# A change to a kernel

A Trainium2 kernel in raw Bass. Each change is traced through the code before it is run; then its result is given, and at the end why.

## The inputs

From the reference program:

~~~python
kernel_name = 'mk_conv_seq_d2_conv_nchw128_r4_8f1e76'
~~~

The reference program's inputs, by name, type and shape:

~~~text
x: float32 [8, 32, 32, 32]
L0_conv_ln1_g: float32 [32]
L0_conv_ln1_b: float32 [32]
L0_conv_scale: float32 [1]
L0_conv_q1: float32 [32, 32, 1, 1]
L0_conv_q3: float32 [32, 32, 3, 3]
L0_conv_k1: float32 [32, 32, 1, 1]
L0_conv_k3: float32 [32, 32, 3, 3]
L0_conv_v1: float32 [32, 32, 1, 1]
L0_conv_v3: float32 [32, 32, 3, 3]
L0_conv_o_w: float32 [32, 32, 1, 1]
L0_conv_ln2_g: float32 [32]
L0_conv_ln2_b: float32 [32]
L0_conv_g1: float32 [64, 32, 1, 1]
L0_conv_g3: float32 [64, 64, 3, 3]
L0_conv_i1: float32 [64, 32, 1, 1]
L0_conv_i3: float32 [64, 64, 3, 3]
L0_conv_r1: float32 [32, 64, 1, 1]
L1_conv_conv1_w: float32 [32, 32, 3, 3]
L1_conv_conv1_b: float32 [32]
L1_conv_conv2_w: float32 [32, 32, 3, 3]
L1_conv_conv2_b: float32 [32]
L1_conv_mask_w: float32 [32, 32, 3, 3]
L1_conv_mask_b: float32 [32]
L1_conv_q_w: float32 [32, 32, 1, 1]
L1_conv_q_b: float32 [32]
L1_conv_k_w: float32 [32, 32, 1, 1]
L1_conv_k_b: float32 [32]
L1_conv_v_w: float32 [32, 32, 1, 1]
L1_conv_v_b: float32 [32]
~~~

## The kernel

This version passes the check below. Parts that the changes do not touch are left out, as marked.

~~~python
from contextlib import ExitStack
import concourse.bass as bass
from concourse import mybir
F32 = mybir.dt.float32
BF16 = mybir.dt.bfloat16
ALU = mybir.AluOpType
ACT = mybir.ActivationFunctionType
AX = mybir.AxisListType
P = 128
B, C, H, W = 8, 32, 32, 32
PAIRS = B // 2
R = P // C
RH = H // R
BLK = RH * W
PW = W + 2
PLANE = (H + 2) * W
D = 4
EC = 64
# ... lines 19 to 23 left out
KEYS = KH * KW
TA, TB = RH // TH, W // TW
UNITS = 2 * TA * TB
UPB = UNITS // 2
KSLOT = 64
GI_BANKS = (1, 3, 2, 0)
K_EQ, K_HEAD, K_SELJ, K_AVG, K_ID, K_WIN = 0, 32, 160, 164, 292, 420
K_END = K_WIN + UPB * KEYS
V_BC1, V_BC2, V_BM, V_BQ, V_BK, V_BV, V_SCALE, V_LN, V_OW = 0, 1, 2, 3, 4, 5, 6, 7, 7 + 4 * W
V_END = V_OW + D * C
WD = W // D
SLOTS = D + 3
I_MEAN, I_SHIFT, I_MOMENT, I_WAIT, I_BLOCK_VAR, I_VAR, I_RSTD = range(7)
class Signal:
    def __init__(self, sem, per_pair, start):
        counts = [per_pair] * PAIRS if isinstance(per_pair, int) else per_pair
        self.sem, self.counts, self.start = sem, counts, start
# ... lines 41 to 43 left out
    def before(self, pair):
        return self.at(pair, 0)
    def done(self, pair):
        return self.at(pair, self.counts[pair])
def build(nc, x, shape_consts, vectors, w1_qkv, w3_qkv, w1_gi, w3_gi, conv_w, l1_qkv, r1_t, out):
    with ExitStack() as ctx:
        def sb(name, shape, dt=F32):
            return ctx.enter_context(nc.sbuf_tensor(name, shape, dt))
# ... lines 52 to 54 left out
        def signal(name, per_pair, start=0):
            signals.append(Signal(sem(name), per_pair, start))
            return signals[-1]
        ps = ctx.enter_context(nc.psum_tensor("ps", [P, 8, BANK], F32))
# ... lines 59 to 68 left out
        w_bd = sb("w_bd", [P, 3, P])
        w_r1 = sb("w_r1", [P, 2, C])
        ident_bf = sb("ident_bf", [P, P], BF16)
        win_bf = sb("win_bf", [P, UPB * KEYS], BF16)
        inv_scale = sb("inv_scale", [P, 1])
        half_bm = sb("half_bm", [P, 1])
        ones = sb("ones", [P, 2 * BLK])
        neg_half = sb("neg_half", [P, 2 * RH])
        x_norm = sb("x_norm", [P, 2, BLK])
        x_res = sb("x_res", [P, 2, BLK])
        x1 = sb("x1", [P, 2, BLK])
        x2 = sb("x2", [P, 2, BLK])
        out_s = sb("out_s", [P, 2, BLK])
        ln1_out = sb("ln1_out", [P, SLOTS, 2, RH * WD])
        ln2_out = sb("ln2_out", [P, 2, BLK])
# ... lines 84 to 90 stand in the diff
        ln_c, ln_d, ln_q = [[sb(f"{t}_{n}", [P, 2 * RH, W]) for n in (1, 2)] for t in ("ln_c", "ln_d", "ln_q")]
        ln_s = [sb(f"ln_s_{n}", [P, 4, 2 * RH]) for n in (1, 2)]
        qk_t = sb("qk_t", [P, 2, BANK])
        v4 = sb("v4", [P, 2, BLK])
        sc_m = sb("sc_m", [P, 2 * D, C])
        sc_d = sb("sc_d", [P, 2 * D])
        sm = sb("sm", [P, 4, 2 * D])
        mix_p = sb("mix_p", [P, 2, D, C])
        mix_s = sb("mix_s", [P, 2, C])
        mix = sb("mix", [P, 2, R, C])
        gate = sb("gate", [P, 4, BANK])
        gi = sb("gi", [P, 2, BANK])
        hn = sb("hn", [P, 2, BLK])
        hc = sb("hc", [P, 2, BLK])
        st6 = sb("st6", [P, 2, 6])
# ... lines 106 to 109 left out
        omm = sb("omm", [P, 2 * BLK])
        xm = sb("xm", [P, 2, RH + 2, PW])
        q_bd = sb("q_bd", [P, UNITS, R, TH * TW])
        k_h = sb("k_h", [P, 2, RH + 2, PW])
        xw = sb("xw", [P, UNITS, KEYS])
        v_t = sb("v_t", [P, UNITS // 2, P])
        prob = sb("prob", [P, UNITS, KSLOT])
        wsm = sb("wsm", [P, 3, UNITS])
        p_t = sb("p_t", [P, UNITS // 2 * R, 2, TH * TW])
        out1 = sb("out1", [P, 2 * BLK])
        res = sb("res", [P, 2 * BLK])
        pv = sb("pv", [P, 2 * BLK])
        dif = sb("dif", [P, 2 * BLK])
        table_in = sb("table_in", [P, 1])
        s_consts, s_vec = sem("shape_consts_loaded"), sem("vectors_loaded")
# ... lines 125 to 136 stand in the diff
        g_qkt_sb = signal("qkt_in_sbuf", 2)
        g_v4 = signal("v4_in_psum", 1, start=1)
        g_v4_sb = signal("v4_in_sbuf", 1)
        g_gram = signal("gram_in_psum", 1, start=1)
        g_score = signal("score_steps", 11)
        g_rep = signal("scores_by_head", 1)
        g_pexp = signal("head_exp", 1)
        g_y = signal("attn_out_in_psum", 1, start=1)
        g_x1 = signal("x1_done", 1)
        g_i = signal("gate_info_in_psum", 4, start=1)
        g_gelu = signal("gelu_done", 4)
        g_gi = signal("gated", 4, start=1)
        g_r1 = signal("r1_in_psum", 1, start=1)
        g_x2 = signal("x2_done", 1, start=1)
        g_xw = signal("key_windows", 2 * TA)
# ... lines 152 to 189 left out
            return 2 if early else 5
        def mask_bank(early):
            return 3 if early else 6
        def conv2_bank(early):
            return 1 if early else 7
        def flat(t):
            return t.rearrange("p i m -> p (i m)")
        def plane(t):
            return t[:, :, :].rearrange("p i (y x) -> p i y x", x=W)
        def shift_copies(copy, src, planes, s, row_blocks):
            cut_left, cut_right = max(1 - s, 0), max(s - 1, 0)
            n = W - cut_left - cut_right
            for r in row_blocks:
                ins = copy(plane(planes)[C * s:C * s + C, :, 1 + RH * r:1 + RH * r + RH, cut_left:cut_left + n],
# ... lines 204 to 219 stand in the diff
            def load(dst, loaded, pair):
                sp.dma_start(flat(dst[:, :, :]).unsqueeze(1), x_dram[:, bass.ts(pair, 1), :])\
                  .then_inc(loaded.sem, 16)
            load(x_norm, g_xn, 0)
            sp.dma_start(vec[:, :], vectors).then_inc(s_vec, 16)
            sp.dma_start(w1b[:, :], w1_gi).then_inc(s_w, 16)
            sp.dma_start(w3b[:, :, :, :], w3_gi).then_inc(s_w, 16)
            sp.wait_ge(s_zero_bd, 3)
            sp.dma_start(w_conv[0:3 * C, :, :, :], conv_w).then_inc(s_diag, 16)
            for r in range(R):
                sp.dma_start(w_bd[C * r:C * r + C, :, C * r:C * r + C], l1_qkv).then_inc(s_diag, 16)
            for h in range(2):
                sp.dma_start(w_r1[EC * h:EC * h + EC, h, :], r1_t).then_inc(s_diag, 16)
            for g in signals:
# ... lines 234 to 243 stand in the diff
                sp.dma_start(xm[0:P - C, :, RH + 1, :], xm[C:P, :, 1, :]).then_inc(g_halo.sem, 16)
            def store(pair):
                sp.wait_ge(g_fin.sem, g_fin.done(pair))
                sp.dma_start(out_dram[:, bass.ts(pair, 1), :], flat(out_s[:, :, :]).unsqueeze(1))\
                  .then_inc(g_out.sem, 16)
            def load_norm(pair):
                sp.wait_ge(g_ln[0].sem, g_ln[0].at(pair - 1, 2))
                load(x_norm, g_xn, pair)
            def load_res(pair):
                if not is_first(pair):
                    sp.wait_ge(g_x1.sem, g_x1.done(pair - 1))
                load(x_res, g_x, pair)
            def step(pair, norm):
                if norm:
# ... lines 258 to 260 left out
                if norm:
                    ln1_planes(pair + 3)
                store(pair)
            load_norm(1)
            sp.wait_ge(s_zero, Z_LN1)
            ln1_planes(0)
            load_res(0)
            ln1_planes(1)
            load_norm(2)
            load_res(1)
            ln1_planes(2)
            step(0, True)
            step(PAIRS - 3, False)
            but_last, last = PAIRS - 2, PAIRS - 1
# ... lines 275 to 278 left out
            sp.wait_ge(g_out.sem, g_out.done(last))
        @block.gpsimd
        def _(pool):
            nc.gpsimd.memset(neg_half[:, :], -0.5).then_inc(s_zero, 1)
            nc.gpsimd.memset(ones[:, :], 1.0).then_inc(s_zero, 1)
            def clear(t, done=s_zero):
                nc.gpsimd.memset(t[:], 0.0).then_inc(done, 1)
            def rstd(n, pair):
                g, rs = g_ln[n], g_rs[n]
# ... lines 288 to 294 left out
            def scaled_weights(pair):
                pool.wait_ge(g_inr.sem, g_inr.done(pair))
                pool.wait_ge(g_c2.sem, g_c2.before(pair))
# ... lines 298 to 302 left out
            def residual(pair):
                g = g_res
                pool.wait_ge(g_xm.sem, g_xm.at(pair, 1))
                pool.wait_ge(g_fin.sem, g_fin.before(pair))
# ... lines 307 to 312 left out
                pool.wait_ge(g.sem, g.at(pair, 3))
                nc.gpsimd.tensor_tensor(res[:, :], res[:, :], dif[:, :], ALU.subtract).then_inc(g.sem, 1)
            def final(pair):
                g = g_fin
                pool.wait_ge(g_pv_sb.sem, g_pv_sb.done(pair))
                nc.gpsimd.tensor_tensor(dif[:, :], pv[:, :], omm[:, :], ALU.mult).then_inc(g.sem, 1)
                pool.wait_ge(g.sem, g.at(pair, 1))
                pool.wait_ge(g_out.sem, g_out.before(pair))
                nc.gpsimd.tensor_tensor(flat(out_s[:, :, :]), dif[:, :], res[:, :], ALU.add).then_inc(g.sem, 1)
            def step(pair, norm):
                residual(pair)
                if norm:
                    rstd(0, pair + 3)
                rstd(1, pair + 2)
# ... lines 327 to 338 stand in the diff
            clear(prob, s_late)
            clear(p_t, s_late)
            rstd(1, 0)
            rstd(0, 2)
            pool.wait_ge(s_diag, 16 * (1 + R + 2))
            rstd(1, 1)
            inorm_rstd(0)
            scaled_weights(0)
            step(0, True)
            step(PAIRS - 3, False)
            but_last, last = PAIRS - 2, PAIRS - 1
            residual(but_last)
            inorm_rstd(last)
            scaled_weights(last)
            final(but_last)
            residual(last)
        @block.scalar
        def _(act):
            act.dma_start(w1a[:, :], w1_qkv).then_inc(s_w, 16)
            act.dma_start(w3a[:, :, :, :], w3_qkv).then_inc(s_w, 16)
            act.dma_start(kc[:, :], shape_consts).then_inc(s_consts, 16)
            def squares(n, pair):
                g, sq = g_ln[n], g_sq[n]
                act.wait_ge(g.sem, g.at(pair, 2))
                nc.scalar.activation(ln_q[n][:, :, :], ln_c[n][:, :, :], ACT.Square).then_inc(sq.sem, 1)
            def act_copy(o, i):
# ... lines 365 to 375 stand in the diff
                act.wait_ge(g_qkt.sem, g_qkt.at(pair, i + 1))
                act.wait_ge(g_gram.sem, g_gram.before(pair))
                nc.scalar.activation(qk_t[:, i, :], ps[:, i, :], ACT.Copy).then_inc(g_qkt_sb.sem, 1)
            def v4_evac(pair):
                act.wait_ge(g_v4.sem, g_v4.done(pair))
                act.wait_ge(g_y.sem, g_y.before(pair))
                nc.scalar.activation(v4[:, :, :].rearrange("p i m -> p (i m)"), ps[:, 2, :], ACT.Copy)\
                  .then_inc(g_v4_sb.sem, 1)
            def load_exp_table():
                nc.scalar.activation(table_in[:, :], vec[:, V_SCALE:V_SCALE + 1], ACT.Exp)
            def head_exp(pair):
                act.wait_ge(g_score.sem, g_score.at(pair, 5))
                nc.scalar.activation(sm[:, 2, :], sm[:, 1, :], ACT.Exp).then_inc(g_pexp.sem, 1)
            def gelu(pair, n):
                act.wait_ge(g_i.sem, g_i.at(pair, n + 1))
                act.wait_ge(g_gi.sem, g_gi.before(pair))
                nc.scalar.activation(gate[EC:P, n, :], ps[0:EC, GI_BANKS[n], :], ACT.Gelu).then_inc(g_gelu.sem, 1)
            def conv1_evac(pair, early=False):
                act.wait_ge(g_in.sem, g_in.at(pair, 1))
                act.wait_ge(g_act.sem, g_act.before(pair))
                nc.scalar.activation(hc[:, :, :].rearrange("p i m -> p (i m)"), ps[:, conv1_bank(early), :],
                                     ACT.Identity, bias=vec[:, V_BC1:V_BC1 + 1]).then_inc(g_c1_sb.sem, 1)
            def tanh_mask(pair, early=False):
                act.wait_ge(g_mk.sem, g_mk.done(pair))
                act.wait_ge(g_xm.sem, g_xm.before(pair))
                act.wait_ge(g_res.sem, g_res.before(pair))
                nc.scalar.activation(th[:, :], ps[:, mask_bank(early), :], ACT.Tanh, bias=half_bm[:, 0:1], scale=0.5)\
                  .then_inc(g_th.sem, 1)
            def out1_evac(pair, early=False):
                act.wait_ge(g_c2.sem, g_c2.done(pair))
                act.wait_ge(g_res.sem, g_res.before(pair))
# ... lines 407 to 409 left out
            def q_evac(pair):
                act.wait_ge(g_q.sem, g_q.done(pair))
                act.wait_ge(g_s.sem, g_s.before(pair))
                for r in range(R // 2):
# ... lines 414 to 417 left out
            def k_evac(pair):
                act.wait_ge(g_k.sem, g_k.done(pair))
                for i in range(2):
                    nc.scalar.activation(k_h[:, i, :, :].rearrange("p y x -> p (y x)"),
                                         ps[:, 5 + i, 0:(RH + 2) * PW], ACT.Identity,
                                         bias=vec[:, V_BK:V_BK + 1]).then_inc(g_k_sb.sem, 1)
            def key_windows(pair):
                act.wait_ge(g_halo.sem, g_halo.done(pair))
                act.wait_ge(g_v.sem, g_v.before(pair))
                for ia in range(2 * TA):
                    i, a = ia // TA, ia % TA
                    for b in range(TB):
                        ins = nc.scalar.activation(
                            xw[:, TB * ia + b, :].rearrange("p (y x) -> p y x", x=KW),
                            xm[:, i, TH * a:TH * a + KH, TW * b:TW * b + KW], ACT.Copy)
                    ins.then_inc(g_xw.sem, 1)
# ... lines 434 to 438 left out
            def probs_t(pair):
                act.wait_ge(g_pv.sem, g_pv.before(pair))
                for t in range(2):
                    act.wait_ge(g_t.sem, g_t.at(pair, t + 1))
                    for h in range(2):
                        rows = slice(KSLOT * h, KSLOT * h + KSLOT)
                        nc.scalar.activation(p_t[rows, 4 * R * t:4 * R * t + 4 * R, h, :],
                                             ps[rows, (7, 4)[t], :].rearrange("p (q m) -> p q m", m=TH * TW),
                                             ACT.Copy).then_inc(g_t_sb.sem, 1)
            def pv_evac(pair):
                act.wait_ge(g_pv.sem, g_pv.done(pair))
                act.wait_ge(g_fin.sem, g_fin.before(pair))
                nc.scalar.activation(pv[:, :], ps[:, 5, :], ACT.Identity, bias=vec[:, V_BV:V_BV + 1])\
                  .then_inc(g_pv_sb.sem, 1)
            def ln1_planes(pair):
                planes("ln1", ln1_out, sh_ln1, g_ln[0], g_v4, pair)
            def ln2_planes(pair):
                planes("ln2", ln2_out, sh_ln2, g_ln[1], g_i, pair)
            def x2_planes(pair):
                planes("x2", x2, sh_x2, g_x2, g_c1, pair)
            def in_planes(pair):
                planes("in", act_c, sh_in, g_lr, g_c2, pair)
            def step(pair, norm):
# ... lines 462 to 467 left out
                v4_evac(pair + 2)
# ... lines 469 to 478 left out
                gelu(pair + 1, 0)
                gelu(pair + 1, 1)
                if norm:
                    ln1_planes(pair + 3)
                gelu(pair + 1, 2)
                gelu(pair + 1, 3)
                probs_t(pair)
                x2_planes(pair + 1)
                pv_evac(pair)
            act.wait_ge(s_vec, 16)
            load_exp_table()
            squares(0, 0)
            act.wait_ge(s_zero, Z_LN1)
            ln1_planes(0)
# ... lines 493 to 501 stand in the diff
            act.wait_ge(s_zero, Z_PADS)
            ln2_planes(0)
            v4_evac(1)
            head_exp(1)
            squares(0, 2)
            gelu(0, 0)
            gelu(0, 1)
            gelu(0, 2)
            gelu(0, 3)
# ... lines 511 to 517 stand in the diff
            load_exp_table()
            squares(1, last)
            conv1_evac(but_last)
            in_planes(but_last)
            ln2_planes(last)
            tanh_mask(but_last)
            out1_evac(but_last)
            gelu(last, 0)
            gelu(last, 1)
            q_evac(but_last)
            k_evac(but_last)
            gelu(last, 2)
            gelu(last, 3)
            key_windows(but_last)
            x2_planes(last)
            window_exp(but_last)
            conv1_evac(last, True)
            in_planes(last)
            tanh_mask(last, True)
            probs_t(but_last)
            pv_evac(but_last)
            q_evac(last)
            k_evac(last)
            key_windows(last)
            window_exp(last)
            out1_evac(last, True)
            probs_t(last)
        @block.vector
        def _(dve):
# ... lines 547 to 552 stand in the diff
                qk_f = ps[:, 0, 0:12 * C].rearrange("p (d m y o) -> p d m y o", d=2, m=2, o=C)
                for d in range(2):
                    nc.vector.tensor_copy(w_qk[:, :, d, :, :].rearrange("p y m o -> p m y o"), qk_f[:, d])\
                      .then_inc(s_wready, 1)
                nc.vector.tensor_copy(w_v[:, :, :], ps[:, 2, 0:3 * C].rearrange("p (y o) -> p y o", o=C))\
                  .then_inc(s_wready, 1)
            def other_constants():
                dve.wait_ge(s_fold, 2)
                gi_f = ps[0:3 * C, 1, 0:6 * EC].rearrange("p (m y o) -> p m y o", m=2, o=EC)
                nc.vector.tensor_copy(w_gi[:, :, :, :].rearrange("p y m o -> p m y o"), gi_f).then_inc(s_wready, 1)
                nc.vector.reciprocal(inv_scale[:, :], vec[:, V_SCALE:V_SCALE + 1]).then_inc(s_wready, 1)
                nc.vector.tensor_scalar(half_bm[:, :], vec[:, V_BM:V_BM + 1], 0.5, None, ALU.mult)\
                  .then_inc(s_wready, 1)
                dve.wait_ge(s_consts, 16)
                nc.vector.tensor_copy(ident_bf[:, :], kc[:, K_ID:K_ID + P]).then_inc(s_wready, 1)
                nc.vector.tensor_copy(win_bf[:, :], kc[:, K_WIN:K_END]).then_inc(s_wready, 1)
                dve.wait_ge(s_wready, W_ALL)
            def clear(*buffers):
                for t in buffers:
                    nc.vector.memset(t[:], 0.0).then_inc(s_late, 1)
            def ln_per_row(n, k):
                return ln_s[n][:, k, :].unsqueeze(2).broadcast_to([P, 2 * RH, W])
            def ln_per_col(k):
                return vec[:, V_LN + W * k:V_LN + W * k + W].unsqueeze(1).broadcast_to([P, 2 * RH, W])
            def ln_center(n, src, pair):
                g = g_ln[n]
                x3 = src.rearrange("p i (y x) -> p (i y) x", x=W)
                nc.vector.reduce_sum(ln_s[n][:, 0, :], x3, AX.X).then_inc(g.sem, 1)
                dve.wait_ge(g.sem, g.at(pair, 1))
                nc.vector.scalar_tensor_tensor(out=ln_c[n][:, :, :], in0=ln_per_row(n, 0), scalar=1.0 / W, in1=x3,
# ... lines 583 to 586 left out
            def ln_var(n, pair):
                g, sq = g_ln[n], g_sq[n]
# ... lines 589 to 591 left out
                nc.vector.tensor_scalar(ln_s[n][:, 2, :], ln_s[n][:, 1, :], 1.0 / W, EPS, ALU.mult, ALU.add)\
                  .then_inc(g.sem, 1)
            def ln_apply(n, dst, name, pair):
                g, rs = g_ln[n], g_rs[n]
                dve.wait_ge(rs.sem, rs.done(pair))
                nc.vector.tensor_tensor(ln_d[n][:, :, :], ln_d[n][:, :, :], ln_per_row(n, 3), ALU.mult)\
                  .then_inc(g.sem, 1)
                dve.wait_ge(g.sem, g.at(pair, 6))
                planes_read(name, pair)
                by_col, centered = ln_per_col(2 * n + 1), ln_d[n][:, :, :]
                if n == 0:
                    to = dst[:, 1:1 + D, :, :].rearrange("p d i (y x) -> p d (i y) x", x=WD)
                    by_col, centered = [t.rearrange("p y (x d) -> p d y x", d=D) for t in (by_col, centered)]
                else:
                    to = dst[:, :, :].rearrange("p i (y x) -> p (i y) x", x=W)
                nc.vector.tensor_tensor(to, by_col, centered, ALU.subtract).then_inc(g.sem, 1)
            def ln1_neighbours(pair):
                g = g_ln[0]
                dve.wait_ge(g.sem, g.at(pair, 7))
                rows = ln1_out[:, :, :, :].rearrange("p d i (y x) -> p d (i y) x", x=WD)
                nc.vector.tensor_copy(rows[:, 0, :, 1:WD], rows[:, D, :, 0:WD - 1]).then_inc(g.sem, 1)
                nc.vector.tensor_copy(rows[:, D + 1:SLOTS, :, 0:WD - 1], rows[:, 1:SLOTS - D, :, 1:WD])\
                  .then_inc(g.sem, 1)
            def planes_read(name, pair):
                for engine, g in planes_by[name].items():
                    if engine != "dve":
# ... lines 618 to 628 stand in the diff
                dve.wait_ge(g_xn.sem, g_xn.done(pair))
                ln_center(0, x_norm[:, :, :], pair)
            def ln1_apply(pair):
                ln_apply(0, ln1_out, "ln1", pair)
                ln1_neighbours(pair)
                planes("ln1", ln1_out, sh_ln1, g_ln[0], g_v4, pair)
            sm3 = [sm[:, k, :].rearrange("p (i e) -> p i e", e=D) for k in range(3)]
            def per_image(col):
                return sm[:, 3, col:col + 2].unsqueeze(2).broadcast_to([P, 2, D])
            def head_scores(pair):
                g = g_score
                dve.wait_ge(g_gram.sem, g_gram.done(pair))
                eq = kc[:, K_EQ:K_EQ + C].unsqueeze(1).broadcast_to([P, 2 * D, C])
                nc.vector.tensor_tensor(sc_m[:, :, :], ps[:, 3, 0:2 * P].rearrange("p (e c) -> p e c", c=C),
                                        eq, ALU.mult).then_inc(g.sem, 1)
                dve.wait_ge(g.sem, g.at(pair, 1))
                nc.vector.reduce_sum(sc_d[:, :], sc_m[:, :, :], AX.X).then_inc(g.sem, 1)
            def head_max(pair):
                g = g_score
                dve.wait_ge(g_rep.sem, g_rep.done(pair))
                nc.vector.tensor_scalar(sm[:, 0, :], ps[:, 3, 2 * P:2 * P + 2 * D], inv_scale[:, 0:1], None,
# ... lines 650 to 654 left out
            def head_mix(pair):
# ... lines 656 to 663 left out
                for i in range(2):
                    p_b = sm[:, 0, D * i:D * i + D].unsqueeze(2).broadcast_to([P, D, C])
                    ow = vec[:, V_OW:V_OW + D * C].rearrange("p (e o) -> p e o", o=C)
# ... lines 667 to 672 left out
                sel = kc[:, K_SELJ:K_SELJ + R].unsqueeze(2).broadcast_to([P, R, C])
                for i in range(2):
                    mul = nc.vector.tensor_tensor(mix[:, i, :, :], sel,
                                                  mix_s[:, i, :].unsqueeze(1).broadcast_to([P, R, C]), ALU.mult)
# ... lines 677 to 684 left out
            def ln2_apply(pair):
                ln_apply(1, ln2_out, "ln2", pair)
                planes("ln2", ln2_out, sh_ln2, g_ln[1], g_i, pair)
            def gated(pair, n):
                dve.wait_ge(g_gelu.sem, g_gelu.at(pair, n + 1))
                dve.wait_ge(g_r1.sem, g_r1.before(pair))
                nc.vector.tensor_tensor(gi[EC * (n % 2):EC * (n % 2) + EC, n // 2, :], ps[EC:P, GI_BANKS[n], :],
                                        gate[EC:P, n, :], ALU.mult).then_inc(g_gi.sem, 1)
            def x2_sum(pair):
                dve.wait_ge(g_r1.sem, g_r1.done(pair))
                dve.wait_ge(g_res.sem, g_res.before(pair))
# ... lines 696 to 698 left out
            def inorm(pair, early=False):
                g = g_in
                dve.wait_ge(g_c1.sem, g_c1.done(pair))
                dve.wait_ge(g_avg.sem, g_avg.before(pair))
                for i in range(2):
                    ins = nc.vector.bn_stats(st6[:, i, :], ps[:, conv1_bank(early), BLK * i:BLK * i + BLK])
                ins.then_inc(g.sem, 1)
                dve.wait_ge(g.sem, g.at(pair, 1))
                nc.vector.memset(inorm_v[:, I_WAIT, :], 0.0)
                for i in range(2):
                    ins = nc.vector.bn_aggr(st[:, i, :], st6[:, i, :])
                ins.then_inc(g.sem, 1)
# ... lines 711 to 713 left out
            def inorm_mean(pair, early=False):
# ... lines 715 to 723 left out
                for i in range(2):
                    shift = inorm_v[:, I_SHIFT, i:i + 1]
                    ins = nc.vector.scalar_tensor_tensor(
                        out=inorm_v[:, I_MOMENT, i:i + 1], in0=shift, scalar=shift,
                        in1=inorm_v[:, I_BLOCK_VAR, i:i + 1], op0=ALU.mult, op1=ALU.add)
                ins.then_inc(g.sem, 1)
            def center(pair):
                dve.wait_ge(g_c1_sb.sem, g_c1_sb.done(pair))
                dve.wait_ge(g_in.sem, g_in.at(pair, 5))
                dve.wait_ge(g_lr.sem, g_lr.before(pair))
                for i in range(2):
                    ins = nc.vector.tensor_scalar(hn[:, i, :], hc[:, i, :], inorm_v[:, I_MEAN, i:i + 1], None,
                                                  ALU.subtract)
                ins.then_inc(g_act.sem, 1)
# ... lines 738 to 740 left out
            def lrelu(pair):
                dve.wait_ge(g_c2.sem, g_c2.before(pair))
# ... lines 743 to 747 left out
            def in_planes(pair):
                planes("in", act_c, sh_in, g_lr, g_c2, pair)
            def scaled_act(pair):
                dve.wait_ge(g_inr.sem, g_inr.done(pair))
                dve.wait_ge(g_lr.sem, g_lr.done(pair))
                dve.wait_ge(g_xm.sem, g_xm.before(pair))
                for i in range(2):
                    ins = nc.vector.tensor_scalar(act_in[:, i, :], act_c[:, i, :], inorm_v[:, I_RSTD, i:i + 1], None,
                                                  ALU.mult)
                ins.then_inc(g_sc.sem, 1)
            def masked(pair):
# ... lines 759 to 762 left out
                dve.wait_ge(g_v.sem, g_v.before(pair))
                nc.vector.tensor_tensor(xm[:, :, 1:1 + RH, 1:1 + W],
                                        msk[:, :].rearrange("p (i y x) -> p i y x", i=2, x=W),
                                        act_in[:, :, :].rearrange("p i (y x) -> p i y x", x=W), ALU.mult)\
                  .then_inc(g_xm.sem, 1)
            def q_evac(pair):
                dve.wait_ge(g_q.sem, g_q.done(pair))
                dve.wait_ge(g_s.sem, g_s.before(pair))
                for r in range(R // 2, R):
# ... lines 772 to 775 left out
            def v_evac(pair):
                dve.wait_ge(g_v.sem, g_v.done(pair))
                dve.wait_ge(g_pv.sem, g_pv.before(pair))
# ... lines 779 to 781 left out
            def window_softmax(pair):
                g = g_sm
                dve.wait_ge(g_t.sem, g_t.before(pair))
# ... lines 785 to 804 left out
            def final(pair):
                g = g_fin
                dve.wait_ge(g_fin.sem, g_fin.before(pair))
# ... lines 808 to 812 left out
                dve.wait_ge(g_out.sem, g_out.before(pair))
                nc.vector.tensor_tensor(flat(out_s[:, :, :]), dif[:, :], res[:, :], ALU.add).then_inc(g.sem, 1)
            def x2_all(pair):
                x2_sum(pair)
                planes("x2", x2, sh_x2, g_x2, g_c1, pair)
            def step(pair, norm):
# ... lines 819 to 839 left out
                window_probs(pair)
                if norm:
                    ln1_apply(pair + 3)
                gated(pair + 1, 0)
                gated(pair + 1, 1)
                gated(pair + 1, 2)
                gated(pair + 1, 3)
                x2_all(pair + 1)
            ln1_center(0)
            ln_var(0, 0)
            dve.wait_ge(s_zero_bd, 6)
            folded_qkv()
            dve.wait_ge(s_zero, Z_LN1)
            ln1_apply(0)
# ... lines 854 to 866 stand in the diff
            ln2_apply(0)
            head_scores(1)
            head_max(1)
# ... lines 870 to 876 stand in the diff
            gated(0, 3)
            x2_all(0)
            ln1_apply(2)
            step(0, True)
            step(PAIRS - 3, False)
            but_last, last = PAIRS - 2, PAIRS - 1
            ln2_center(last)
            ln_var(1, last)
            inorm(but_last)
            inorm_mean(but_last)
            center(but_last)
            variance(but_last)
            lrelu(but_last)
            in_planes(but_last)
# ... lines 891 to 916 left out
        def _(pe):
# ... lines 918 to 925 left out
            for s in range(3):
                mm = nc.tensor.matmul(ps[C * s:C * s + C, 2, 0:3 * C], w1a[:, 2 * C:3 * C], w3a[:, s, 2, :],
                                      start=True, stop=True)
            mm.then_inc(s_fold, 1)
            for m in range(2):
                for s in range(3):
                    mm = nc.tensor.matmul(ps[C * s:C * s + C, 1, 3 * EC * m:3 * EC * m + 3 * EC],
                                          w1b[:, C * m:C * m + C], w3b[:, s, m, :], start=True, stop=True)
            mm.then_inc(s_fold, 1)
            def block_conv(planes, bank, weight):
                for dy in range(3):
                    for r in range(R):
                        mm = nc.tensor.matmul(ps[C * r:C * r + C, bank, :], weight(dy),
                                              plane(planes)[:, :, RH * r + dy:RH * r + dy + RH, 0:W],
                                              start=(dy == 0), stop=(dy == 2))
                return mm
            def planes_ready(name, pair):
                for g in planes_by[name].values():
                    pe.wait_ge(g.sem, g.done(pair))
            def qk(pair, i, halves=(0, 1)):
                planes_ready("ln1", pair)
                if i == 1 and not is_first(pair):
                    pe.wait_ge(g_x2.sem, g_x2.before(pair - 1))
                for h in halves:
                    for d in range(0, D, 2):
                        to = ps[:, i, 2 * P * h:2 * P * h + 2 * P]\
# ... lines 952 to 958 stand in the diff
                    mm.then_inc(g_qkt.sem, 1)
            def v_by_head(pair):
# ... lines 961 to 967 stand in the diff
                if not is_first(pair):
                    pe.wait_ge(g_x1.sem, g_x1.done(pair - 1))
                for i in range(2):
                    pe.wait_ge(g_qkt_sb.sem, g_qkt_sb.at(pair, i + 1))
                    t = qk_t[:, i, :].rearrange("p (h m k) -> p h m k", h=2, m=2)
                    for h in range(2):
                        mm = nc.tensor.matmul(ps[:, 3, P * i:P * i + P], t[:, h, 1, :], t[:, h, 0, :],
                                              start=(h == 0), stop=(h == 1))
                mm.then_inc(g_gram.sem, 1)
            def by_head(pair):
                pe.wait_ge(g_score.sem, g_score.at(pair, 2))
                nc.tensor.matmul(ps[:, 3, 2 * P:2 * P + 2 * D], kc[:, K_HEAD:K_HEAD + P], sc_d[:, :],
                                 start=True, stop=True).then_inc(g_rep.sem, 1)
            def attn_out(pair):
                pe.wait_ge(g_score.sem, g_score.done(pair))
                pe.wait_ge(g_v4_sb.sem, g_v4_sb.done(pair))
                for i in range(2):
                    mm = nc.tensor.matmul(ps[:, 3, BLK * i:BLK * i + BLK],
                                          mix[:, i, :, :].rearrange("p j o -> p (j o)"), v4[:, i, :],
                                          start=True, stop=True)
                mm.then_inc(g_y.sem, 1)
# ... lines 989 to 992 left out
            def gate_info(pair, i):
                xs = plane(sh_ln2)
                planes_ready("ln2", pair)
                pe.wait_ge(g_x1.sem, g_x1.done(pair))
                for h in range(2):
                    for dy in range(3):
                        y = H // 2 * h + dy
                        mm = nc.tensor.matmul(ps[:, GI_BANKS[2 * i + h], :],
                                              w_gi[:, dy, :, :].rearrange("p m o -> p (m o)"),
                                              xs[:, i, y:y + H // 2, 0:W], start=(dy == 0), stop=(dy == 2))
                    mm.then_inc(g_i.sem, 1)
            def reduce_1(pair):
                pe.wait_ge(g_gi.sem, g_gi.done(pair))
                for r in range(R):
                    mm = nc.tensor.matmul(ps[C * r:C * r + C, 1, :], w_r1[:, r // 2, :],
                                          gi[:, :, BLK * (r % 2):BLK * (r % 2) + BLK], start=True, stop=True)
                mm.then_inc(g_r1.sem, 1)
            def conv1(pair, early=False):
                planes_ready("x2", pair)
                if not early:
                    pe.wait_ge(g_t_sb.sem, g_t_sb.before(pair))
                block_conv(sh_x2, conv1_bank(early), lambda dy: w_conv[:, 0, dy, :]).then_inc(g_c1.sem, 1)
            def average_mean(pair, early=False):
                avg = kc[:, K_AVG:K_AVG + P]
                pe.wait_ge(g_in.sem, g_in.at(pair, 2))
                if not early:
                    pe.wait_ge(g_pv_sb.sem, g_pv_sb.before(pair))
# ... lines 1020 to 1025 left out
            def refine_conv(k, bank):
                for i in range(2):
                    for dy in range(3):
                        for r in range(R):
                            mm = nc.tensor.matmul(ps[C * r:C * r + C, bank, BLK * i:BLK * i + BLK],
                                                  w_in[:, i, k, dy, :],
                                                  plane(sh_in)[:, i, RH * r + dy:RH * r + dy + RH, 0:W],
                                                  start=(dy == 0), stop=(dy == 2))
                return mm
# ... lines 1035 to 1040 left out
            def window_q(pair):
                pe.wait_ge(g_xm.sem, g_xm.done(pair))
                for ia in range(2 * TA):
                    i, a = ia // TA, ia % TA
                    rhs = xm[:, i, 1 + TH * a:1 + TH * a + TH, 1:1 + W]\
                        .rearrange("p y (b x) -> p b y x", x=TW)
                    mm = nc.tensor.matmul(ps[:, 4, P * ia:P * ia + P], w_bd[:, 0, :], rhs, start=True, stop=True)
                mm.then_inc(g_q.sem, 1)
            def window_k(pair):
                pe.wait_ge(g_pv_sb.sem, g_pv_sb.before(pair))
# ... lines 1051 to 1053 left out
                for i in range(2):
                    mm = nc.tensor.matmul(ps[:, 5 + i, 0:(RH + 2) * PW], w_bd[:, 1, :],
                                          xm[:, i, :, :].rearrange("p y x -> p (y x)"), start=True, stop=True)
                mm.then_inc(g_k.sem, 1)
            def window_v(pair, early=False):
# ... lines 1059 to 1062 left out
                for u in range(UNITS):
                    half, t = u % 2, u // 2
                    mm = nc.tensor.matmul(ps[KSLOT * half:KSLOT * half + KEYS, (7, 4)[t // 4],
                                             P * (t % 4):P * (t % 4) + P],
                                          xw[:, u, :], w_bd[:, 2, :], start=True, stop=True)
                mm.then_inc(g_v.sem, 1)
            def window_scores(pair):
                pe.wait_ge(g_q_sb.sem, g_q_sb.done(pair))
                pe.wait_ge(g_k_sb.sem, g_k_sb.done(pair))
                for bank in range(2):
                    nc.tensor.matmul(ps[:, 5 + bank, 0:UPB * KEYS], ident_bf[:, :], win_bf[:, :],
                                     start=True, stop=False, skip_group_check=True)
                    for n in range(UPB):
                        u = UPB * bank + n
                        i, a, b = u // (TA * TB), u // TB % TA, u % TB
                        for r in range(0, R, 2):
                            mm = nc.tensor.matmul(ps[C * r:C * r + 2 * C, 5 + bank, KEYS * n:KEYS * n + KEYS],
# ... lines 1080 to 1082 left out
                    mm.then_inc(g_s.sem, 1)
            def probs_transposed(pair):
                for t in range(UNITS // 2):
# ... lines 1086 to 1088 left out
                    mm = nc.tensor.transpose(ps[:, (7, 4)[t // 4], P * (t % 4):P * (t % 4) + P],
                                             prob[:, 2 * t:2 * t + 2, :].rearrange("p u k -> p (u k)"),
                                             kc[:, K_ID:K_ID + P])
                    if t % 4 == 3:
                        mm.then_inc(g_t.sem, 1)
            def window_out(pair):
                pe.wait_ge(g_t_sb.sem, g_t_sb.done(pair))
                for t in range(UNITS // 2):
                    i, a, b = t // (TA * TB // 2), t // (TB // 2) % TA, 2 * (t % (TB // 2))
                    for r in range(R):
                        o = ps[C * r:C * r + C, 5, :].rearrange("p (i a y b x) -> p i a b y x", i=2, a=TA, b=TB, x=TW)
                        mm = nc.tensor.matmul(o[:, i, a, b:b + 2, :, :], v_t[:, t, C * r:C * r + C],
                                              p_t[:, R * t + r, :, :].rearrange("p h m -> p (h m)"),
                                              start=True, stop=True)
                mm.then_inc(g_pv.sem, 1)
            def step(pair, norm):
                attn_out(pair + 1)
                conv1(pair)
                qk(pair + 2, 0)
                average_mean(pair)
                qk(pair + 2, 1, (0,))
                average_var(pair)
                qk(pair + 2, 1, (1,))
                gram(pair + 2)
                v_by_head(pair + 2)
                mask_conv(pair)
                by_head(pair + 2)
                conv2(pair)
                front_read(pair + 2)
                window_q(pair)
                window_k(pair)
                window_scores(pair)
                window_v(pair)
                gate_info(pair + 1, 0)
                gate_info(pair + 1, 1)
                probs_transposed(pair)
                reduce_1(pair + 1)
                window_out(pair)
            pe.wait_ge(s_wready, W_QKV)
            qk(0, 0)
            pe.wait_ge(s_fold, 2)
# ... lines 1130 to 1140 stand in the diff
            by_head(1)
            front_read(1)
            pe.wait_ge(s_wready, W_ALL)
            pe.wait_ge(s_diag, 16 * (1 + R + 2))
# ... lines 1145 to 1151 stand in the diff
            attn_out(last)
            conv1(but_last)
            average_mean(but_last)
            average_var(but_last)
            mask_conv(but_last)
            conv2(but_last)
            gate_info(last, 0)
            window_q(but_last)
            window_k(but_last)
            gate_info(last, 1)
            reduce_1(last)
            window_scores(but_last)
            conv1(last, True)
            window_v(but_last)
            average_mean(last, True)
# ... lines 1167 to 1177 left out
def shape_constants():
# ... lines 1179 to 1182 left out
    c[:, K_HEAD:K_HEAD + P] = (p[:, None] // C == p // C) & (p[:, None] % C // D == p % C // D)
    c[:, K_SELJ:K_SELJ + R] = p[:, None] % D == np.arange(R)
    c[:, K_AVG:K_AVG + P] = (p[:, None] % C == p % C) / R
# ... lines 1186 to 1191 left out
def kernel(**inputs):
# ... lines 1193 to 1198 left out
    def by_partition(v):
        return np.tile(v.reshape(C, 1), (R, 1))
# ... lines 1201 to 1204 left out
    o_rows = L0["o_w"].reshape(C, C // D, D).transpose(1, 2, 0)
    o_rows = np.tile(np.repeat(o_rows.reshape(C // D, D * C), D, axis=0), (R, 1))
    arrays = {
        "x": a["x"].reshape(PAIRS, 2, C, R, BLK).transpose(0, 3, 2, 1, 4).reshape(PAIRS, P, 2 * BLK),
# ... lines 1209 to 1229 left out
    args.append(nc.dram_tensor("out_x", (PAIRS, P, 2 * BLK), F32, kind="ExternalOutput").ap())
    build(nc, *args)
    out = run_bass_kernel_spmd(nc, [feed], core_ids=[0]).results[0]["out_x"]
    return out.reshape(PAIRS, R, C, 2, BLK).transpose(0, 3, 2, 1, 4).reshape(B, C, H, W)
~~~

## The check

Each version is built for the chip and then run in the instruction-level simulator with its race detector on. The run must end, and the outputs must be finite and agree with the reference within bounds. A version can fail by a data race, a semaphore race, a deadlock, NaN or inf, wrong values, a read of memory that it has not written, or a refusal by the build. The simulator fills memory that was never written with NaN and refuses most reads of bytes that still belong to an earlier tile. The race detector takes semaphore waits and drains, with what follows from them, as order. Queue order serves between TensorE's matmuls and transposes, except in the row-tile case below; on another engine it does not order a compute instruction's write after an earlier compute instruction's read, whatever the distance. It also counts as data races, when nothing orders them, two engines on one PSUM bank and 32-partition quadrant, reads included; two matmuls from different row tiles of one tiling mode into one bank and quadrant; and two Pool instructions in which different Q7 cores both read or both write the same 16 partitions, the cores being counted from each operand's start partition. A wait on an engine's compute instruction covers its earlier compute instructions. Most reads of SBUF or PSUM bytes last written under another tensor's name are refused, padding included.

## Change 1, to the kernel above

~~~diff
--- before.py
+++ after.py
@@ -84,7 +84,7 @@
         act_c = sb("act_c", [P, 2, BLK])
         act_in = sb("act_in", [P, 2, BLK])
         w_in = sb("w_in", [P, 2, 2, 3, C])
-        sh_ln1 = sb("sh_ln1", [P, D, 2, (H + 2) * WD])
+        sh_ln1 = [sb(f"sh_ln1_{n}", [P, D, 2, (H + 2) * WD]) for n in (1, 2)]
         sh_ln2 = sb("sh_ln2", [3 * C, 2, PLANE])
         sh_x2 = sb("sh_x2", [P, 2, PLANE])
         sh_in = sb("sh_in", [P, 2, PLANE])
@@ -125,12 +125,19 @@
         s_w, s_diag = sem("fold_weights_loaded"), sem("other_weights_loaded")
         s_zero, s_zero_bd, s_late = sem("planes_cleared"), sem("weights_cleared"), sem("window_buffers_cleared")
         s_fold, s_wready = sem("folds_in_psum"), sem("constants_prepared")
+        copies = [{"dve": [(3, r) for r in range(R)] + [(0, r) for r in range(R)],
+                   "act": [(1, 3)] + [(2, r) for r in range(R)],
+                   "dma": [(1, r) for r in range(3)]} for _ in range(PAIRS)]
+        copies[1] = {"dve": [(3, r) for r in range(R)] + [(0, 0), (0, 1)],
+                     "act": [(1, 2), (1, 3)] + [(2, r) for r in range(R)],
+                     "dma": [(0, 2), (0, 3), (1, 0), (1, 1)]}
         g_xn = signal("x_for_norm_loaded", 16)
         g_x = signal("x_for_sum_loaded", 16)
         g_ln = [signal("ln1_steps", 9), signal("ln2_steps", 7)]
         g_sq = [signal("ln1_squares", 1), signal("ln2_squares", 1)]
         g_rs = [signal("ln1_rstd", 1), signal("ln2_rstd", 1)]
-        planes_by = {n: {e: signal(f"{n}_planes_{e}", 16 * R // 2 if e == "dma" else 1, start=1)
+        planes_by = {n: {e: signal(f"{n}_planes_{e}",
+                                   [16 * len(c["dma"]) for c in copies] if e == "dma" else 1, start=1)
                          for e in (("dma",) if n == "ln1" else ()) + ("dve", "act")}
                      for n in ("ln1", "ln2", "x2", "in")}
         g_qkt = signal("qkt_in_psum", 2)
@@ -204,16 +211,20 @@
                            src[C * r:C * r + C, :, :].rearrange("p i (y x) -> p i y x", x=W)
                            [:, :, :, cut_right:cut_right + n])
             return ins
-        def slot_planes(s, r):
+        def slot_planes(pair, s, r):
             at = (1 + RH * r) * WD
-            return sh_ln1[C * s:C * s + C, :, :, at:at + RH * WD].rearrange("p d i m -> p (d i) m")
+            return sh_ln1[pair % 2][C * s:C * s + C, :, :, at:at + RH * WD].rearrange("p d i m -> p (d i) m")
         def slots_of(s, r):
             return ln1_out[C * r:C * r + C, s:s + D, :, :].rearrange("p d i m -> p (d i) m")
-        def slot_copies(copy, s, row_blocks):
-            for r in row_blocks:
-                ins = copy(slot_planes(s, r), slots_of(s, r))
+        def slot_copies(copy, pair, engine):
+            for s, r in copies[pair][engine]:
+                ins = copy(slot_planes(pair, s, r), slots_of(s, r))
             return ins
-        Z_LN1, Z_LN2, Z_X2, Z_IN, Z_PADS = 3, 4, 5, 6, 7
+        def slots_free(engine, pair):
+            if pair > 1:
+                engine.wait_ge(g_v4.sem, g_v4.done(pair - 2))
+        Z_LN1 = 4
+        Z_PADS = Z_LN1 + 7
         W_QKV, W_ALL = 3, 8
         @block.sync
         def _(sp):
@@ -234,10 +245,10 @@
                 if g.start:
                     sp.sem_inc(g.sem, g.start)
             def ln1_planes(pair):
-                sp.wait_ge(g_v4.sem, g_v4.before(pair))
+                slots_free(sp, pair)
                 sp.wait_ge(g_ln[0].sem, g_ln[0].done(pair))
-                for r in range(R // 2):
-                    sp.dma_start(slot_planes(1, r), slots_of(1, r)).then_inc(planes_by["ln1"]["dma"].sem, 16)
+                for s, r in copies[pair]["dma"]:
+                    sp.dma_start(slot_planes(pair, s, r), slots_of(s, r)).then_inc(planes_by["ln1"]["dma"].sem, 16)
             def halo(pair):
                 sp.wait_ge(g_xm.sem, g_xm.done(pair))
                 sp.dma_start(xm[C:P, :, 0, :], xm[0:P - C, :, RH, :]).then_inc(g_halo.sem, 16)
@@ -327,12 +338,19 @@
                 inorm_rstd(pair + 1)
                 scaled_weights(pair + 1)
                 final(pair)
-            clear(sh_ln1)
+            def clear_rows(t, width):
+                nc.gpsimd.memset(t.rearrange("p n (y x) -> p n y x", x=width)[:, :, 0:H + 2:H + 1, :], 0.0)\
+                  .then_inc(s_zero, 1)
+            def clear_edges(t):
+                clear_rows(t[0:3 * C, :, :], W)
+                nc.gpsimd.memset(plane(t)[0:3 * C, :, 1:1 + H, 0:W:W - 1], 0.0).then_inc(s_zero, 1)
+            for n in range(2):
+                clear_rows(sh_ln1[n][:, :, :, :].rearrange("p d i m -> p (d i) m"), WD)
+            clear_edges(sh_ln2)
+            clear_edges(sh_x2)
+            clear_edges(sh_in)
             pool.wait_ge(s_zero, 1)
             rstd(0, 0)
-            clear(sh_ln2)
-            clear(sh_x2)
-            clear(sh_in)
             rstd(0, 1)
             clear(xm)
             clear(q_bd, s_late)
@@ -365,11 +383,11 @@
                 return nc.scalar.activation(o, i, ACT.Copy)
             def planes(name, src, dst, src_ready, reader, pair):
                 act.wait_ge(src_ready.sem, src_ready.done(pair))
-                act.wait_ge(reader.sem, reader.before(pair))
                 if name == "ln1":
-                    slot_copies(act_copy, 1, range(R // 2, R))
-                    slot_copies(act_copy, 2, range(R)).then_inc(planes_by[name]["act"].sem, 1)
+                    slots_free(act, pair)
+                    slot_copies(act_copy, pair, "act").then_inc(planes_by[name]["act"].sem, 1)
                 else:
+                    act.wait_ge(reader.sem, reader.before(pair))
                     shift_copies(act_copy, src, dst, 1, (R - 1,))
                     shift_copies(act_copy, src, dst, 2, range(R)).then_inc(planes_by[name]["act"].sem, 1)
             def qk_t_evac(pair, i):
@@ -493,9 +511,9 @@
             squares(0, 1)
             qk_t_evac(0, 0)
             qk_t_evac(0, 1)
+            ln1_planes(1)
+            v4_evac(0)
             head_exp(0)
-            v4_evac(0)
-            ln1_planes(1)
             squares(1, 0)
             qk_t_evac(1, 0)
             qk_t_evac(1, 1)
@@ -511,7 +529,7 @@
             x2_planes(0)
             ln1_planes(2)
             act.wait_ge(s_wready, W_ALL)
-            act.wait_ge(s_late, 5)
+            act.wait_ge(s_late, 7)
             step(0, True)
             step(PAIRS - 3, False)
             but_last, last = PAIRS - 2, PAIRS - 1
@@ -547,6 +565,7 @@
             for t in (w_bd, w_r1, w_conv, ps[:, 0, 0:12 * C], ps[:, 2, 0:3 * C]):
                 nc.vector.memset(t[:], 0.0).then_inc(s_zero_bd, 1)
             nc.vector.memset(ln1_out[:, :, :, :], 0.0).then_inc(s_zero_bd, 1)
+            nc.vector.memset(sh_x2[3 * C:P, :, :], 0.0).then_inc(s_late, 1)
             dve.wait_ge(s_vec, 16)
             def folded_qkv():
                 dve.wait_ge(s_fold, 1)
@@ -618,11 +637,11 @@
                         dve.wait_ge(g.sem, g.before(pair))
             def planes(name, src, dst, src_ready, reader, pair):
                 dve.wait_ge(src_ready.sem, src_ready.done(pair))
-                dve.wait_ge(reader.sem, reader.before(pair))
                 if name == "ln1":
-                    slot_copies(nc.vector.tensor_copy, 3, range(R))
-                    slot_copies(nc.vector.tensor_copy, 0, range(R)).then_inc(planes_by[name]["dve"].sem, 1)
+                    slots_free(dve, pair)
+                    slot_copies(nc.vector.tensor_copy, pair, "dve").then_inc(planes_by[name]["dve"].sem, 1)
                 else:
+                    dve.wait_ge(reader.sem, reader.before(pair))
                     shift_copies(nc.vector.tensor_copy, src, dst, 1, range(R - 1))
                     shift_copies(nc.vector.tensor_copy, src, dst, 0, range(R)).then_inc(planes_by[name]["dve"].sem, 1)
             def ln1_center(pair):
@@ -854,13 +873,11 @@
             ln1_center(1)
             ln_var(0, 1)
             other_constants()
-            clear(ps[:, 4, :], ps[:, 7, :])
-            ln_apply(0, ln1_out, "ln1", 1)
-            ln1_neighbours(1)
+            clear(sh_in[3 * C:P, :, :], ps[:, 4, :], ps[:, 7, :])
+            ln1_apply(1)
             head_scores(0)
             head_max(0)
             head_mix(0)
-            planes("ln1", ln1_out, sh_ln1, g_ln[0], g_v4, 1)
             ln2_center(0)
             ln_var(1, 0)
             dve.wait_ge(s_zero, Z_PADS)
@@ -870,7 +887,7 @@
             ln1_center(2)
             head_mix(1)
             ln_var(0, 2)
-            dve.wait_ge(s_late, 5)
+            dve.wait_ge(s_late, 7)
             gated(0, 0)
             gated(0, 1)
             gated(0, 2)
@@ -952,7 +969,7 @@
                             .rearrange("p (m d c) -> p d m c", m=2, d=D)[:, d:d + 2, :, :]
                         for dy in range(3):
                             y = H // 2 * h + dy
-                            mm = nc.tensor.matmul(to, sh_ln1[:, d, i, WD * y:WD * y + P],
+                            mm = nc.tensor.matmul(to, sh_ln1[pair % 2][:, d, i, WD * y:WD * y + P],
                                                   w_qk[:, dy, :, :, :].rearrange("p d m c -> p (d m c)"),
                                                   start=(dy == 0), stop=(dy == 2), skip_group_check=True)
                 if 1 in halves:
@@ -961,7 +978,7 @@
                 for dy in range(3):
                     for d in range(D):
                         mm = nc.tensor.matmul(ps[C * d:C * d + C, 2, :], w_v[:, dy, :],
-                                              sh_ln1[:, d, :, WD * dy:WD * dy + WD * H],
+                                              sh_ln1[pair % 2][:, d, :, WD * dy:WD * dy + WD * H],
                                               start=(dy == 0), stop=(dy == 2))
                 mm.then_inc(g_v4.sem, 1)
             def gram(pair):
@@ -1130,11 +1147,11 @@
             pe.wait_ge(s_wready, W_QKV + 1)
             qk(0, 1)
             gram(0)
+            v_by_head(0)
             pe.wait_ge(s_consts, 16)
             by_head(0)
-            v_by_head(0)
+            qk(1, 0)
             attn_out(0)
-            qk(1, 0)
             qk(1, 1)
             gram(1)
             v_by_head(1)
@@ -1145,7 +1162,7 @@
             gate_info(0, 0)
             gate_info(0, 1)
             reduce_1(0)
-            pe.wait_ge(s_late, 5)
+            pe.wait_ge(s_late, 7)
             step(0, True)
             step(PAIRS - 3, False)
             but_last, last = PAIRS - 2, PAIRS - 1
~~~

### Trace

1. The hunks in order.
- `sh_ln1` becomes two buffers [P, D, 2, 34·8], chosen by `pair % 2`.
- A `copies` table assigns (s, r) blocks to dve, act and dma. The dma signal counts become 48, 64, 48, 48.
- `slot_planes` and `slot_copies` take `pair`. `slots_free` waits for `g_v4.done(pair - 2)`. `Z_LN1 = 4`, `Z_PADS = 11`.
- SP `ln1_planes` uses `slots_free` and the table.
- Pool clears only pad rows and edge columns, all ahead of `rstd(0, 0)`.
- ACT `planes` uses `slots_free` for ln1.
- ACT prologue order: `ln1_planes(1)`, `v4_evac(0)`, `head_exp(0)`.
- ACT, DVE and PE `s_late` waits go from 5 to 7.
- DVE gains memsets of `sh_x2[96:128]` and `sh_in[96:128]` on `s_late`.
- DVE `planes` uses `slots_free`, and `ln1_apply(1)` runs whole before `head_scores(0)`.
- PE reads `sh_ln1[pair % 2]`. PE order: `v_by_head(0)` before `by_head(0)`, `qk(1, 0)` before `attn_out(0)`.

2. Coverage of `sh_ln1`. Default pair: s=3 and s=0 all r on DVE, (1,3) and s=2 on ACT, (1,0..2) by DMA: 8+5+3 = 16 blocks. Pair 1: DVE s=3, (0,0), (0,1); ACT (1,2), (1,3), s=2; DMA (0,2), (0,3), (1,0), (1,1): 6+6+4 = 16, each once. Block r covers rows 1+8r to 8+8r, so rows 1..32. `0:H + 2:H + 1` clears rows 0 and 33 of both buffers on 128 partitions. `v_by_head` reads elements 8·dy to 8·dy+256, at most 272, the row length. Every read byte has a writer.

3. Counts on `s_zero`. `neg_half` 1, `ones` 2, the two `clear_rows` 3 and 4, three `clear_edges` with two increments each 5..10, `clear(xm)` 11. `Z_LN1 = 4` and `Z_PADS = 11` match. All increments come from Pool and sit on the memsets. The `pool.wait_ge(s_zero, 1)` still precedes `rstd(0, 0)`. In `clear_edges` the row memset touches rows 0 and 33 and the column memset rows 1..32, so the bytes are disjoint. Each memset starts at partition 0, so the same core writes the same 16 partitions, and the Pool rule is not met.

4. Coverage of the shifted planes. For s=0, `cut_left` = 1 and columns 1..31 are written; s=1 writes all; s=2 has `cut_right` = 1 and writes 0..30. Columns 0 and 31 are cleared on partitions 0:96 by `0:W:W - 1`. Partitions 96:128 of `sh_x2` and `sh_in` are zeroed whole by DVE; `sh_ln2` has only 96. No NaN remains. The copies overwrite cleared edge columns: DVE and ACT wait `s_zero` at `Z_PADS` before `ln2` planes, and the `x2` and `in` planes follow those waits in the same queues.

5. Counts on `s_late`. Pool gives `q_bd`, `prob`, `p_t`: 3. DVE gives `sh_x2`, `sh_in`, bank 4, bank 7: 4. The total is 7, and every printed wait is for the full 7, so no partial count is ambiguous. PE first reads `sh_x2` in `conv1(0)` inside `step(0, True)`, after `pe.wait_ge(s_late, 7)`.

6. Reuse of the two buffers. Pair 2 overwrites buffer 0 after `g_v4.done(0)`, pair 3 buffer 1 after `g_v4.done(1)`. `v_by_head(p)` is issued after all `qk(p, ·)`, and a wait on it covers those. Pair 1's first writes to buffer 1 follow the `Z_LN1` wait on SP, ACT and DVE. On the DMA semaphore, pair p+1's DMAs wait `g_ln[0].done(p+1)`, which follows `planes_read` waiting for pair p's full dma count, so DMA batches do not mix.

7. Does `qk(1, 0)` overwrite bank 0 while it is read? Bank 0 of pair 0 is read by `qk_t_evac(0, 0)`. `gram(0)` waits `g_qkt_sb.at(0, 1)` and `at(0, 2)` earlier in PE's queue, which closes it. DVE's `folded_qkv` reads of banks 0 and 2 are covered by `s_wready` at 3, and `other_constants`' read of bank 1 by `W_QKV + 1`. `v_by_head(0)` into bank 2 comes after both waits.

8. Bank 2 against the removed waits. `v_by_head` has no wait of its own beyond what precedes it. `v_by_head(1)` must follow `v4_evac(0)`: `attn_out(0)` waits `g_v4_sb.done(0)` and still precedes it. `v4_evac(1)` waits `g_y.before(1)`, that is `attn_out(0)`. For pair 2, `v_by_head(2)` follows `attn_out(1)`, and bank 2 is also `GI_BANKS[2]`, whose reader `gated(0, 2)` is covered by `reduce_1(0)` waiting `g_gi.done(0)`. In steady state the PE order is unchanged.

9. Did the dropped `g_v4.before(pair)` waits carry other orders? On ACT, `ln1_planes(1)` waited for `v_by_head(0)`. What follows it has its own waits: `v4_evac(0)` on `g_v4.done(0)`, `qk_t_evac(1, ·)` on `g_gram.before(1)`. On DVE, `head_scores(0)` waits `g_gram.done(0)`. In the steps, `ln1_planes(pair + 3)` used to cover `v_by_head(pair + 2)`; ACT's `v4_evac(pair + 2)` waits the same count earlier in the step. On DVE, `gated(pair + 1, n)` waits on gelu, which follows `gate_info(pair + 1)`, later on PE than `v_by_head(pair + 2)`. On SP, `store` and the loads wait on `g_fin`, `g_x1`, `g_ln`.

10. Bank 3. `by_head(0)` waits `g_score.at(0, 2)`, after DVE's read of the gram. `attn_out(0)` waits `g_score.done(0)`. `gram(1)` waits `g_x1.done(0)`. ACT's `v4_evac(0)` reads bank 2 while PE writes 3 or 0: no shared bank.

11. Deadlock in the new prologue. `qk(1, 0)` needs pair 1 planes from all three engines. DVE runs `ln1_apply(1)` needing `rstd(0, 1)`, which needs `ln_var(0, 1)`, `squares(0, 1)` and `x_norm` of pair 1 (`load_norm(1)`, ahead on SP). `planes_read` needs pair 0 planes of ACT and SP, issued earlier. ACT reaches `ln1_planes(1)` after `qk_t_evac(0, 1)`, which needs `qk(0, 1)`, which needs `s_wready` 4 from `other_constants`, ahead of `ln1_apply(1)`. SP's `ln1_planes(1)` follows `load_res(0)`, which has no wait. `head_mix(0)` needs `head_exp(0)`, after `v4_evac(0)`, which needs `v_by_head(0)`, now earlier on PE. `by_head(0)` needs `head_scores(0)`, which waits on the gram and then on its own first step. No cycle forms.

12. Same-engine neighbours. `ln1_apply(1)`: `planes` waits `g_ln[0].done(1)` before reading `ln1_out`. DVE's own slot copies of pair 0 read `ln1_out` before `ln_apply` of pair 1 overwrites it; `planes_read` skips dve, but the waits on `g.at(1, 6)` are on later DVE instructions and cover them. The DVE memsets write partitions 96:128, which no copy touches.

13. Legality and space. The new copies span 32 partitions starting at multiples of 32. Pool memsets target SBUF with three free dimensions at most and steps of 33·32 elements or less. The DMAs move 8 runs of 256 bytes per partition. Growth is 4·2·272·4 = 8704 bytes per partition; several allocations are left out, so the total cannot be formed.

14. Weighing. No printed line shows a race, an unwritten read or a cycle. `Signal.at` and `front_read` are left out. The riskiest new access is pair 2's copy into `sh_ln1[0]` while PE may still read pair 0, closed by `engine.wait_ge(g_v4.sem, g_v4.done(pair - 2))`. The version is expected to pass.

Verdict before the run: it passes the check (chance of passing: 80 in 100).

### Result

The version passed the check.

## Why change 1 passed

A near version failed with a data race:

~~~text
RaceCondition: Serialization hazard (Pool instruction with Q7 core 4 writing SBUF partitions 64-79 then Pool instruction with Q7 core 0 writing SBUF partitions 64-79): the earlier instruction is Pool instruction #8 and engine Pool is only synchronized with Pool instructions through #4 when the current instruction issues; two Q7 cores both reading, or both writing, the same 16 SBUF partitions at the same time can corrupt data and hang the Pool engine (seen on trn2 hardware). Make the Pool engine wait for the earlier instruction's completion before it issues the current one.
Earlier instruction:
[cut]
~~~

From that version to this one:

~~~diff
--- before.py
+++ after.py
@@ -225,5 +225,5 @@
                 engine.wait_ge(g_v4.sem, g_v4.done(pair - 2))
         Z_LN1 = 4
-        Z_PADS = Z_LN1 + 12
+        Z_PADS = Z_LN1 + 7
         W_QKV, W_ALL = 3, 8
         @block.sync
@@ -339,13 +339,10 @@
                 scaled_weights(pair + 1)
                 final(pair)
-            def clear_part(t):
-                nc.gpsimd.memset(t, 0.0).then_inc(s_zero, 1)
             def clear_rows(t, width):
-                clear_part(t.rearrange("p n (y x) -> p n y x", x=width)[:, :, 0:H + 2:H + 1, :])
+                nc.gpsimd.memset(t.rearrange("p n (y x) -> p n y x", x=width)[:, :, 0:H + 2:H + 1, :], 0.0)\
+                  .then_inc(s_zero, 1)
             def clear_edges(t):
-                clear_rows(t[0:2 * C, :, :], W)
-                clear_rows(t[2 * C:3 * C, :, :], W)
-                clear_part(plane(t)[0:C, :, :, 0:1])
-                clear_part(plane(t)[2 * C:3 * C, :, :, W - 1:W])
+                clear_rows(t[0:3 * C, :, :], W)
+                nc.gpsimd.memset(plane(t)[0:3 * C, :, 1:1 + H, 0:W:W - 1], 0.0).then_inc(s_zero, 1)
             for n in range(2):
                 clear_rows(sh_ln1[n][:, :, :, :].rearrange("p d i m -> p (d i) m"), WD)
~~~

The most fragile place was Pool's new partial clearing of `sh_ln1`, `sh_ln2`, `sh_x2` and `sh_in`: back-to-back memsets with no wait between them. The rule, from the message and the check: two Pool instructions must not have different Q7 cores writing the same 16 SBUF partitions unordered, the cores being counted from each operand's start partition. The Trainium skill page "GPSIMD Engine Reference" gives the ground: consecutive Pool instructions are no barrier between cores.

In the passing version every clear starts at partition 0: `clear_rows(t[0:3 * C, :, :], W)` and `plane(t)[0:3 * C, :, 1:1 + H, 0:W:W - 1]`. Partitions 64-79 therefore always fall to core 4. The column clear covers rows 1..32 and the row clear rows 0 and 33, so no byte is written twice.

The near version had `clear_rows(t[2 * C:3 * C, :, :], W)`, which starts at partition 64, so core 0 writes 64-79. The message pairs that with an earlier write by core 4 to 64-79, likely the 128-partition `clear_rows` of `sh_ln1`, and no wait on `s_zero` stood between them. Different tensors give no protection, since the rule goes by partition. `Z_PADS = Z_LN1 + 7` matches the new count: 4, six edge memsets, `clear(xm)`, 11. A chip run of either version: not run.

The trace in hindsight. The forecast was right. Step 3 decided it: "Each memset starts at partition 0, so the same core writes the same 16 partitions", which is the rule the near version broke. Steps 2, 4 and 5 closed coverage and counts. One detail of step 13 is false, without effect on the result: the largest step of the Pool memsets is not 33·32 elements but `PLANE` = 34·32 = 1088, the step from one image to the next in `clear_edges`. Step 14 ranked the reuse of `sh_ln1[0]` as riskiest; the near run points at the Pool clears. Step 11 rested on the left-out `rstd` and `ln_var` waits, steps 6 and 7 on `Signal.at`. The pass settles the space total left open in step 13 and the doubts on `Signal.at` and `front_read`, for the build and the simulator only.

To carry over. When a whole-buffer Pool memset is split into partial clears, list each instruction's start partition and count the Q7 cores from it. Two unordered Pool writes that put different cores on the same 16 partitions race even on different tensors, so give them a common start partition, or put a wait or an explicit drain between them.
